# A change to a kernel

A Trainium2 kernel in raw Bass. Each change is traced through the code before it is run; then its result is given, and at the end why.

## The inputs

From the reference program:

~~~python
kernel_name = 'mk_adj_preln_d4_adj_r2_5cfa3b'
~~~

The reference program's inputs, by name, type and shape:

~~~text
x: float32 [8, 1024, 128]
adj: int32 [8, 1024, 1024]
L0_gnn_W: float32 [256, 128]
L0_gnn_b: float32 [128]
L1_gnn_W: float32 [128, 128]
L1_gnn_a: float32 [256, 1]
L2_gnn_W: float32 [128, 128]
L2_gnn_a: float32 [256, 1]
L3_gnn_Wq: float32 [128, 128]
L3_gnn_bq: float32 [128]
L3_gnn_Wk: float32 [128, 128]
L3_gnn_bk: float32 [128]
L3_gnn_Wv: float32 [128, 128]
L3_gnn_bv: float32 [128]
L3_gnn_Wo: float32 [128, 128]
L3_gnn_bo: float32 [128]
~~~

## The kernel

This version passes the check below. Parts that the changes do not touch are left out, as marked.

~~~python
import concourse.bass as bass
from concourse import mybir
from contextlib import ExitStack
F32 = mybir.dt.float32
BF16 = mybir.dt.bfloat16
FP8 = mybir.dt.float8e4
I32 = mybir.dt.int32
U32 = mybir.dt.uint32
ALU = mybir.AluOpType
ACT = mybir.ActivationFunctionType
AX = mybir.AxisListType.X
B, N, C = 8, 1024, 128
P = 128
T = N // P
HALF = N // 2
S = 25
ROUNDS = (S + 7) // 8
WB = 4
NW = N // WB
TOPS = 2 * ROUNDS - 1
# ... lines 21 to 44 left out
PIECES = 2 * ROUNDS + 2
# ... lines 46 to 50 left out
FIRST_TILES = (3, 0, 4, 1, 5, 2, 6, 7)
# ... lines 52 to 57 left out
    def __init__(self, sem, per, skip=0):
        self.sem, self.per, self.skip = sem, per, skip
    def of(self, g, n):
        return g * self.per + (n - self.skip)
# ... lines 62 to 65 left out
def is_first(g):
    return not not_first(g)
class Chain:
    def __init__(self, count, g, n=0):
        self.sem, self.count, self.g, self.n = count.sem, count, g, n
# ... lines 71 to 74 left out
def build(nc, x, adj, W0, b0, W1, a1, W2, a2, Wq, bq, Wk, bk, Wv, bv, Wo, bo, out):
    ctx = ExitStack()
    with ctx:
# ... lines 78 to 113 left out
        wtop = sb("wtop", [P, 2, 8 * ROUNDS])
        wint = sb("wint", [P, 2, 2, 8 * ROUNDS], I32)
        bits = sb("bits", [P, 2, 2, 8 * ROUNDS * WB], I32)
        key2 = sb("key2", [P, 2, 8 * ROUNDS * WB])
        vals = sb("vals", [P, 2, 8 * ROUNDS])
# ... lines 119 to 179 left out
        ps = ctx.enter_context(nc.psum_tensor("ps", [P, 8, HALF], F32))
# ... lines 181 to 187 left out
        def mbank(jt):
            return (ABANK, OUTB)[jt % 2]
        def spread_bank(sl, v):
            return ABANK if sl == 0 and v % 2 else OUTB
        ABANK = 7
        OUTB = 4
        MXB = 5
# ... lines 195 to 223 left out
        key_made = count("key_made", T)
# ... lines 225 to 228 left out
        abank_dve = count("abank_dve", T)
# ... lines 230 to 234 left out
        l0_full = count("l0_full", T)
# ... lines 236 to 306 left out
        def _(sp):
# ... lines 308 to 319 left out
            def load_x(g, par, done):
                if done is not None:
                    sp.wait_ge(abank_dve.sem, abank_dve.of(done, T))
                apart(sp)
                sp.dma_start(x0[:, par, :, :], x[g, :, :].rearrange("(t p) c -> p t c", p=P)).then_inc(x_loaded.sem, 16)
            def load_adj(g, t):
                if t >= 2:
                    sp.wait_ge(adjb_made.sem, adjb_made.of(g, t - 1))
                elif not_first(g):
                    sp.wait_ge(adjb_made.sem, adjb_made.before(g, T - 1 + t))
                apart(sp)
                rt = FIRST_TILES[t] if is_first(g) else t
# ... lines 332 to 335 left out
            def load_stacks(g):
# ... lines 337 to 340 left out
                for h in range(H):
                    for n, (side, part) in enumerate(PART_ORDER):
# ... lines 343 to 346 left out
                        elif h == 0:
                            sp.wait_ge(qk_dve.sem, qk_dve.of(g, (6, 8)[n - 4]))
                        elif h == 1 and n == 1:
# ... lines 350 to 380 left out
            def both(g, par, a, n):
                if n is not None:
# ... lines 383 to 387 left out
                if n is not None:
# ... lines 389 to 392 left out
                if n is not None:
# ... lines 394 to 399 left out
        def _(pool):
# ... lines 401 to 408 left out
            def gather(g, par):
                t0 = PICKED if is_first(g) else 0
                for t in range(t0, T):
                    slot = FIRST_TILES.index(t) if is_first(g) else t
                    pool.wait_ge(idx_ready.sem, idx_ready.of(g, slot + 1))
# ... lines 414 to 417 left out
                    elif not_first(g):
                        pool.wait_ge(rows_used.sem, rows_used.before(g, T - 1 + t))
                    apart(pool)
                    for k in range(S):
                        pool.indirect_dma_start(
                            out=rows[:, t % 2, k * C:(k + 1) * C], out_offset=None, in_=hscr[par][:, :],
                            in_offset=bass.IndirectOffsetOnAxis(ap=idx[:, par, slot, k:k + 1], axis=0),
                        ).then_inc(gathered[t % 2].sem, 16)
            def both(g, par, a, n):
                if a is not None:
# ... lines 428 to 430 left out
        def _(dve):
# ... lines 432 to 527 left out
            def make_key(g, t, bank):
                to = key[:, t // 2 % 2, t % 2, :]
                dve.wait_ge(words_full.sem, words_full.of(g, t + 1))
                V.scalar_tensor_tensor(out=to, in0=ps[:, bank, 0:NW], scalar=0.0, in1=wbase[:, :], op0=ALU.is_gt,
                                       op1=ALU.mult).then_inc(key_based.sem, 1)
                dve.wait_ge(key_based.sem, key_based.of(g, t + 1))
                V.tensor_tensor(to, to, ps[:, bank, 0:NW], ALU.add).then_inc(key_made.sem, 1)
            def eight_more(ch, top, keys, r, ready, width):
                for u in range(2):
                    if ready is None:
                        dve.wait_ge(ch.sem, ch.next())
                    else:
                        dve.wait_ge(key_made.sem, ready + u)
                    apart(dve)
                    V.max(top[:, u, 8 * r:8 * r + 8], keys[:, u, 0:width]).then_inc(ch.sem, 1)
                if r < ROUNDS - 1:
# ... lines 544 to 547 left out
            def list_top(g, q, r):
                if r == 0:
                    eight_more(Chain(list_steps, g, 2 * q * TK), wtop, key[:, q % 2, :, :], r, key_made.of(g, 2 * q + 1), NW)
# ... lines 551 to 561 left out
            def list_places(g, q):
                ch = Chain(list_steps, g, 2 * (q * TK + TOPS + 1))
                spread = lambda v: v.rearrange("p (w a) -> p w a", a=1).broadcast_to([P, 8 * ROUNDS, WB])
                along = lambda v: v.rearrange("p (a b) -> p a b", a=1).broadcast_to([P, 8 * ROUNDS, WB])
# ... lines 566 to 584 left out
            def list_piece(g, q, par, i):
                if i < ROUNDS:
                    list_top(g, q, i)
                elif i == ROUNDS:
                    list_ints(g, q)
                    list_places(g, q)
                elif i <= 2 * ROUNDS:
                    list_vals(g, q, i - ROUNDS - 1)
                else:
                    list_idx(g, q, par)
            def lists(g, q, par, i0=0, i1=PIECES):
                for i in range(i0, i1):
                    list_piece(g, q, par, i)
            def fold_rows(g, t, part):
# ... lines 599 to 603 left out
                elif part == 1:
# ... lines 605 to 608 left out
                else:
# ... lines 610 to 612 left out
                    if t >= (PICKED + 2 if is_first(g) else 2):
                        dve.wait_ge(aggT_full.sem, aggT_full.of(g, t - 1))
                    elif not_first(g):
                        dve.wait_ge(aggT_full.sem, aggT_full.before(g, T - 1 + t))
                    V.tensor_tensor(agg[:, t % 2, :], r[:, 0, :], r[:, 1, :], ALU.max).then_inc(rows_used.sem, 1)
            def reduce_rows(g, t):
                for part in range(3):
                    fold_rows(g, t, part)
            def finish_rows(g, t, par, place=None):
                dve.wait_ge(l0_full.sem, l0_full.of(g, (t if place is None else place) + 1))
                if t == 0 and not_first(g):
                    dve.wait_ge(x_taken.sem, x_taken.before(g, 1))
                V.scalar_tensor_tensor(out=xA[:, t, :], in0=ps[:, ABANK, P:2 * P], scalar=0.0, in1=x0[:, par, t, :],
                                       op0=ALU.max, op1=ALU.add).then_inc(abank_dve.sem, 1)
            def mark_empties(g, par):
# ... lines 628 to 630 left out
                if is_first(g):
# ... lines 632 to 645 left out
            def norm_rows_B(g, l):
                if l == 0:
                    dve.wait_ge(abank_dve.sem, abank_dve.of(g, T))
# ... lines 649 to 666 left out
            def add_max(g, l):
# ... lines 668 to 672 left out
                for t in range(T):
# ... lines 674 to 676 left out
                    V.tensor_tensor_reduce(out=junk_add[:, t % 2, :], in0=banks(MXB), in1=mb[:, t, :], scale=1.0,
# ... lines 678 to 696 left out
            def add_row(g, l):
                dve.wait_ge(c3_full.sem, c3_full.of(g, l + 1))
                V.tensor_copy(c3row[:, :], bankb(MXB)[0:3, :]).then_inc(c3row_ready.sem, 1)
            def add_logits(g, l, beside_tile):
                dve.wait_ge(ns_ready.sem, ns_ready.of(g, l + 1))
                for jt in range(T):
# ... lines 703 to 706 left out
                    elif n == 0 and not_first(g):
# ... lines 708 to 745 left out
            def qkv(g):
# ... lines 747 to 765 left out
                for n in range(2):
                    last = V.tensor_tensor(vaug[:, 4 * n:4 * n + 4, :, 0:D],
                                           ps[:, MXB + n, :].rearrange("p (t h d) -> p t h d", t=4, h=H),
                                           bvb[:, :].rearrange("p (a h d) -> p a h d", a=1, h=H).broadcast_to([P, 4, H, D]), ALU.add)
                last.then_inc(v_ready.sem, 1)
            def head_max(g, grp, middle):
                for hh in range(GH):
                    if hh == 1:
                        middle()
                    for t in range(T):
                        if grp == 0:
                            v = hh * T + t
                            dve.wait_ge(mx_full.sem, mx_full.of(g, v + 1))
                            apart(dve)
                            V.tensor_tensor_reduce(
                                out=junk_first[:, v % 2, :], in0=banks(2 * (v % 2)), in1=mb[:, t, :], scale=1.0,
                                scalar=-HUGE, op0=ALU.add, op1=ALU.max, accum_out=mxp[:, 0, hh, t:t + 1]).then_inc(mx_used.sem, 1)
                        else:
                            for n in range(2):
                                u = MX0 + (((grp - 1) * GH + hh) * T + t) * 2 + n
                                dve.wait_ge(mx_full.sem, mx_full.of(g, u + 1))
                                apart(dve)
                                V.tensor_tensor_reduce(
                                    out=junk[:, n * HALF:(n + 1) * HALF], in0=ps[:, MXB + n, :],
                                    in1=mb[:, t, n * HALF:(n + 1) * HALF], scale=1.0, scalar=-HUGE, op0=ALU.add,
                                    op1=ALU.max, accum_out=mxp[:, n, hh, t:t + 1]).then_inc(mx_used.sem, 1)
                ch = Chain(ch_m, g, 4 * grp)
                neg, r = mneg[:, 0, :, :], mneg[:, 1, :, :]
                dve.wait_ge(mx_used.sem, mx_used.of(g, MX0 + grp * GH * T * 2))
                V.tensor_tensor(neg, mxp[:, 0, :, :], mxp[:, 1 if grp else 0, :, :], ALU.max).then_inc(ch.sem, 1)
                dve.wait_ge(ch.sem, ch.next())
                V.tensor_scalar(m3[:, :, :, 0], neg, -1.0, None, ALU.mult).then_inc(ch.sem, 1)
                dve.wait_ge(ch.sem, ch.next())
                V.scalar_tensor_tensor(out=r, in0=neg, scalar=-1.0, in1=m3[:, :, :, 0], op0=ALU.mult, op1=ALU.subtract).then_inc(ch.sem, 1)
                dve.wait_ge(ch.sem, ch.next())
                V.tensor_copy(m3[:, :, :, 1], r).then_inc(ch.sem, 1)
                dve.wait_ge(ch.sem, ch.next())
                V.tensor_tensor(m3[:, :, :, 2], r, m3[:, :, :, 1], ALU.subtract).then_inc(m_ready.sem, 1)
            def normalise(g):
                ch = Chain(ch_o, g)
                by_tile = att.rearrange("p (i t h d) -> p i t h d", i=2, t=T // 2, h=H)
                for half in range(2):
                    dve.wait_ge(otr_full.sem, otr_full.of(g, half + 1))
                    den = banks(2 * half).rearrange("p (a d) -> p a d", d=D * 2)[:, :, D]
                    V.reciprocal(rdh[:, 2 * half:2 * half + 2, :, :].rearrange("p g t q -> p (g t q)"), den).then_inc(ch.sem, 1)
                    dve.wait_ge(ch.sem, ch.next())
                    for grp in range(2 * half, 2 * half + 2):
                        o = ps[:, grp, :].rearrange("p (t h i d) -> p t h i d", t=T // 2, h=GH, i=2)
                        rd = rdh[:, grp, :, :].rearrange("p t (h i a) -> p t h i a", h=GH, a=1)
                        for ih in range(2):
                            last = V.tensor_tensor(by_tile[:, ih, :, grp * GH:(grp + 1) * GH, :], o[:, :, :, ih, 0:D],
                                                   rd[:, :, :, ih, :].broadcast_to([P, T // 2, GH, D]), ALU.mult)
                    last.then_inc(att_ready.sem, 1)
            def last_residual(half, done):
                dve.wait_ge(y3_full.sem, done)
                for t in range(4 * half, 4 * half + 4):
                    last = V.scalar_tensor_tensor(out=xo[:, t, :], in0=banks(0)[:, t * C:(t + 1) * C],
                                                  scalar=nancol[:, t:t + 1], in1=xB[:, t, :], op0=ALU.add, op1=ALU.add)
                if half == 1:
                    last.then_inc(xo_ready.sem, 1)
            def stages(g, par, a, n):
                def beside(what, *args):
                    if a is not None:
                        what(a, *args)
# ... lines 830 to 865 stand in the diff
                add_max(g, 0)
                if not_first(g):
                    last_residual(0, y3_full.before(g, 1))
                add_row(g, 0)
                if not_first(g):
                    last_residual(1, y3_full.before(g, 2))
                if is_first(g):
                    beside(reduce_rows, 0)
                add_logits(g, 0, beside_first)
                ahead(make_key, 1, ABANK)
# ... lines 876 to 882 stand in the diff
                add_logits(g, 1, beside_second)
                ahead(lists, 0, par, T)
                ahead(make_key, 3, ABANK)
# ... lines 886 to 915 stand in the diff
                    last_residual(1, y3_full.of(g, 2))
            def first(a, n):
                def pair(g, q, par):
                    for u in range(2):
                        make_key(g, 2 * q + u, MXB + u)
                    lists(g, q, par)
                def rest_of_h():
                    dve.wait_ge(hp_act, 1)
                    V.tensor_tensor(hrest, hA[:, :, :], hp[:, 0, :].rearrange("p (t c) -> p t c", t=T), ALU.subtract).then_inc(hp_dve, 1)
                def low_of_h():
                    dve.wait_ge(hp_act, 2)
                    V.tensor_tensor(hp[:, 2, :].rearrange("p (t c) -> p t c", t=T), hrest,
                                    hp[:, 1, :].rearrange("p (t c) -> p t c", t=T), ALU.subtract).then_inc(hp_dve, 1)
                def compare(q):
                    if q >= CHUNKS * PICKED:
                        return
                    sl, c = divmod(q, CHUNKS)
                    w = min(8, S - 8 * c) * P
                    dve.wait_ge(spread_made, sl * QUADS + min(2 * c + 2, QUADS))
                    if q >= 2:
                        dve.wait_ge(picked_full, q - 1)
                    for jt in range(T):
                        V.tensor_scalar(onehot[:, q % 2, jt, 0:w], spread[:, 8 * c * P:8 * c * P + w], jcol[:, jt:jt + 1], None,
                                        ALU.is_equal).then_inc(hot_made, 1)
                def take_max(q):
                    sl, c = divmod(q, CHUNKS)
                    w = min(8, S - 8 * c) * P
                    got = banks(2 * (q % 2))[:, 0:w]
                    n = sl * (CHUNKS + 2) + c
                    dve.wait_ge(picked_full, q + 1)
                    if c == 0:
                        if sl >= 1:
                            dve.wait_ge(acc_done, sl)
                        V.tensor_scalar(acc, got, 0.0, None, ALU.max).then_inc(picked_used, 1)
# ... lines 950 to 955 left out
                        dve.wait_ge(acc_step, 2 * sl + 1)
                        V.tensor_tensor(acc[:, 0:2 * P], acc[:, 0:2 * P], acc[:, 2 * P:4 * P], ALU.max).then_inc(acc_step, 1)
                        dve.wait_ge(acc_step, 2 * sl + 2)
                        V.tensor_tensor(accT[:, sl, :], acc[:, 0:P], acc[:, P:2 * P], ALU.max).then_inc(acc_done, 1)
                norm_rows_A(a, 0)
                pair(a, 0, 0)
                rest_of_h()
                prepare_weights()
                low_of_h()
                compare(0)
                compare(1)
                pair(a, 1, 0)
                for sl in range(PICKED):
                    q = CHUNKS * sl
                    g, n_pair, par = (a, sl + 2, 0) if sl < 2 else (n, 0, 1)
                    if sl >= 1:
                        finish_rows(a, PICKED + sl - 1, 0, 2 * sl - 2)
                    take_max(q)
                    compare(q + 2)
                    make_key(g, 2 * n_pair, MXB)
                    make_key(g, 2 * n_pair + 1, MXB + 1)
                    lists(g, n_pair, par, 0, ROUNDS)
                    take_max(q + 1)
                    compare(q + 3)
                    lists(g, n_pair, par, ROUNDS)
                    if sl >= 1:
                        finish_rows(a, sl - 1, 0, 2 * sl - 1)
                    reduce_rows(a, PICKED + sl)
                    take_max(q + 2)
                    compare(q + 4)
                    if sl == 0:
                        norm_rows_A(n, 1)
                    take_max(q + 3)
                    compare(q + 5)
# ... lines 990 to 1003 stand in the diff
            A = act
            def norm_A(g, par, t):
                if t == 0:
                    act.wait_ge(ch_lnA.sem, ch_lnA.of(g, LN_STEPS))
                    if not_first(g):
                        act.wait_ge(hp_dve, 1)
                        act.wait_ge(h_stored.sem, h_stored.before(g, 16))
                        act.wait_ge(hTA_full.sem, hTA_full.before(g, 2))
                op = A.activation(hA[:, t, :], x0[:, par, t, :], ACT.Relu, bias=lnA[:, t, 11:12], scale=lnA[:, t, 9:10])
                if t == T - 1:
                    op.then_inc(hA_ready.sem, 1)
            def apply_B(g, l, tiles):
                for t in tiles:
                    last = A.activation(xn[:, t, :], (xA if l == 0 else xB)[:, t, :], ACT.Identity,
                                        bias=lnB[:, t, 11:12], scale=lnB[:, t, 9:10])
                last.then_inc(xn_ready.sem, 1)
            def apply_first(g, n):
                if n == 0:
                    act.wait_ge(ch_lnB.sem, ch_lnB.of(g, LN_STEPS))
                    if not_first(g):
                        act.wait_ge(otr_full.sem, otr_full.before(g, 1))
                apply_B(g, 0, range(4 * n, 4 * n + 4))
            def apply_high(g, l):
                act.wait_ge(ch_lnB.sem, ch_lnB.of(g, (l + 1) * LN_STEPS))
                act.wait_ge(hT_full.sem, hT_full.of(g, 2 * l))
                apply_B(g, l, range(4, T))
            def empties_row(g, bank):
                if not_first(g):
                    act.wait_ge(pv_full.sem, pv_full.before(g, 2 * len(ADD_TILES)))
                act.wait_ge(erow_full.sem, erow_full.of(g, 1))
                A.activation(erow[:, :], bankb(bank)[0:1, :], ACT.Copy)
                A.activation(erowb[:, :], bankb(bank)[0:1, :], ACT.Copy).then_inc(erow_ready.sem, 1)
            def adj_bits(g, t):
                act.wait_ge(adjk_loaded[t % 2].sem, adjk_loaded[t % 2].of(g, 16 * (t // 2 + 1)))
                if t >= 1:
                    act.wait_ge(adjT_full.sem, adjT_full.of(g, t))
                elif not_first(g):
                    act.wait_ge(adjT_full.sem, adjT_full.before(g, T))
                A.activation(adjb[:, :], adjk[:, t % 2, :], ACT.Copy).then_inc(adjb_made.sem, 1)
            def adj_T(g, t, bank):
# ... lines 1044 to 1046 left out
                elif not_first(g):
                    act.wait_ge(words_full.sem, words_full.before(g, T))
                A.activation(adjT[:, :], bankb(bank), ACT.Copy).then_inc(adjT_made.sem, 1)
            def evac_hA(g):
                for n in range(2):
# ... lines 1052 to 1055 left out
                    A.activation(hTA[:, n * HALF:(n + 1) * HALF], ps[:, ABANK, :], ACT.Copy).then_inc(abank_act.sem, 1)
            def evac_agg(g, t):
# ... lines 1058 to 1060 left out
                A.activation(aggT[:, :], ps[:, ABANK, 0:P], ACT.Copy).then_inc(abank_act.sem, 1)
# ... lines 1062 to 1068 left out
            def load_mask(g, t):
                if t >= 2:
                    act.wait_ge(mb_made.sem, mb_made.of(g, t - 1))
                elif not_first(g):
# ... lines 1073 to 1080 left out
            def take_x(g):
                act.wait_ge(abank_dve.sem, abank_dve.of(g, T))
# ... lines 1083 to 1142 left out
            def max_rows(g, grp):
                act.wait_ge(m3_full.sem, m3_full.of(g, grp + 1))
                for hh in range(GH):
                    A.activation(stackq[KQ:KS, grp * GH + hh, :], bankb(MXB)[32 * hh:32 * hh + 3, :],
# ... lines 1147 to 1162 left out
            def att_evac(g):
                act.wait_ge(attT_full.sem, attT_full.of(g, 1))
                A.activation(attT, banks(MXB), ACT.Copy).then_inc(attT_ready.sem, 1)
            def stages(g, par, a, n):
                def beside(what, *args):
                    if a is not None:
                        what(a, *args)
                def ahead(what, *args):
                    if n is not None:
                        what(n, *args)
                def bits_first(jt):
                    if jt == 1:
                        beside(evac_agg, 0)
                        take_x(g)
                    if jt == 0:
                        ahead(adj_bits, 0)
                    elif jt == 4:
                        ahead(adj_T, 0, ABANK)
                        ahead(adj_bits, 1)
                    elif jt == 7:
                        ahead(adj_T, 1, ABANK)
                def bits_second(jt):
                    if jt == 0:
                        ahead(adj_bits, 2)
                    elif jt == 3:
                        ahead(adj_T, 2, ABANK)
                    elif jt == 4:
                        ahead(adj_bits, 3)
                    elif jt == 7:
                        ahead(adj_T, 3, ABANK)
                    else:
                        for t in {1: (0, 1), 2: (2, 3), 5: (4, 5), 6: (6, 7)}[jt]:
                            ahead(norm_A, par, t)
                if is_first(g):
                    relu_T(g, 0)
                mask_T(g, 1)
                mask_T(g, 2)
                mask_T(g, 3)
                add_evac(g, 0)
                mask_T(g, 4)
                mask_T(g, 5)
                add_rows_evac(g, 0)
                mask_T(g, 6)
                mask_T(g, 7)
                beside(evac_hA)
                add_exp(g, 0, bits_first)
                beside(evac_agg, 1)
                add_elu(g)
                apply_high(g, 1)
# ... lines 1212 to 1231 stand in the diff
                        ahead(adj_T, t, ABANK)
                exps(g, 0, lambda half: bits_heads(4, half))
                max_rows(g, 1)
                exps(g, 1, lambda half: bits_heads(5, half))
                max_rows(g, 2)
                def late_masks(half):
                    bits_heads(6, half)
                    if half in (11, 13, 15):
                        beside(mask, (half - 11) // 2)
                    if half in (12, 14):
                        beside(load_mask, (half - 12) // 2 + 2)
# ... lines 1243 to 1248 stand in the diff
                        ahead(adj_T, 7, ABANK)
                    if half in (1, 3, 5, 7, 9):
                        beside(mask, (half - 1) // 2 + 3)
                    if half in (0, 2, 4, 6):
                        beside(load_mask, half // 2 + 4)
                exps(g, 3, masks)
                out_copy(g, 3)
                beside(apply_first, 0)
                beside(mask_T, 0)
                beside(apply_first, 1)
                att_evac(g)
                beside(relu_T, 0)
            def first(a, n):
                def tile(g, t):
                    adj_bits(g, t)
                    adj_T(g, t, MXB + t % 2)
                def diagonals(sl):
                    act.wait_ge(idx_ready.sem, idx_ready.of(a, PICKED_SLOT[sl] + 1))
                    A.activation(idxf[:, sl, :], idx[:, 0, PICKED_SLOT[sl], :].bitcast(I32), ACT.Copy).then_inc(idxf_made, 1)
                    act.wait_ge(idxf_made, sl + 1)
                    if sl >= 1:
                        act.wait_ge(spread_full, sl * QUADS)
                    for k in range(S):
                        op = A.activation(diag[:, k * P:(k + 1) * P], ident[:, :], ACT.Copy, scale=idxf[:, sl, k:k + 1])
                        if k % 4 == 3 or k == S - 1:
                            op.then_inc(diag_made, 1)
                def spread_out(sl, v0=0, v1=QUADS):
                    for v in range(v0, v1):
                        w = min(4, S - 4 * v) * P
                        act.wait_ge(spread_full, sl * QUADS + v + 1)
                        if sl >= 1:
                            act.wait_ge(hot_made, T * ((sl - 1) * CHUNKS + v // 2 + 1))
                        A.activation(spread[:, 4 * v * P:4 * v * P + w], ps[:, spread_bank(sl, v), 0:w], ACT.Copy).then_inc(spread_made, 1)
                def evac_first(t, place):
                    act.wait_ge(aggT_full.sem, aggT_full.of(a, t + 1))
                    if place >= 1:
                        act.wait_ge(l0_full.sem, l0_full.of(a, place))
                    A.activation(aggT[:, :], ps[:, ABANK, 0:P], ACT.Copy).then_inc(abank_act.sem, 1)
# ... lines 1287 to 1304 left out
                adj_T(a, 2, MXB)
# ... lines 1306 to 1309 left out
                for sl in range(PICKED):
# ... lines 1311 to 1315 left out
                    adj_T(g, t, MXB)
# ... lines 1317 to 1319 left out
                    adj_T(g, t + 1, MXB + 1)
# ... lines 1321 to 1333 left out
                empties_row(a, ABANK)
# ... lines 1335 to 1339 left out
        def _(pe):
# ... lines 1341 to 1352 left out
            def early_word_T(g, t):
                if t >= 2:
                    pe.wait_ge(key_made.sem, key_made.of(g, t - 1))
                elif not_first(g):
                    pe.wait_ge(key_made.sem, key_made.before(g, T - 1 + t))
                word_T(g, t, MXB + t % 2)
            def early_words(g, t):
                early_word_T(g, t)
                words(g, t, MXB + t % 2)
            def word_T_beside(g, t, a, done):
                if t >= 1:
                    pe.wait_ge(key_made.sem, key_made.of(g, t))
                pe.wait_ge(abank_dve.sem, abank_dve.of(a, done))
                word_T(g, t, ABANK)
# ... lines 1367 to 1384 left out
            def spread_in(sl, v):
# ... lines 1386 to 1389 left out
                elif v >= 2:
# ... lines 1391 to 1412 left out
            def first_out(g, t, place, sl=None):
                if sl is not None:
                    pe.wait_ge(acc_done, sl + 1)
                    pe.wait_ge(abank_dve.sem, abank_dve.of(g, place))
                else:
                    pe.wait_ge(abank_act.sem, abank_act.of(g, 3 + t))
                o = ps[:, ABANK, P:2 * P]
                M(o, hTA[:, t * P:(t + 1) * P], w0[:, 0, :], start=True, stop=False)
                M(o, aggT[:, :] if sl is None else accT[:, sl, :], w0[:, 1, :], start=False, stop=False)
                M(o, ones3[:, 0:P], brow3[:, 0, :], start=False, stop=True).then_inc(l0_full.sem, 1)
            def first_T(g, t, place):
# ... lines 1424 to 1426 left out
                else:
                    pe.wait_ge(abank_dve.sem, abank_dve.of(g, place))
                pe.transpose(ps[:, ABANK, 0:P], agg[:, t % 2, :], ident[:, :]).then_inc(aggT_full.sem, 1)
            def trans_hA(g, n):
# ... lines 1431 to 1434 left out
                else:
                    pe.wait_ge(abank_act.sem, abank_act.of(g, 1 + (PICKED if is_first(g) else 0)))
                for t in range(4 * n, 4 * n + 4):
                    last = pe.transpose(ps[:, ABANK, (t % 4) * P:(t % 4 + 1) * P], hA[:, t, :], ident[:, :])
                last.then_inc(hTA_full.sem, 1)
            def agg_T(g, t, lists_of=None, keys=0):
                if lists_of is not None:
                    pe.wait_ge(key_made.sem, key_made.of(lists_of, keys))
# ... lines 1443 to 1445 left out
                else:
                    pe.wait_ge(abank_dve.sem, abank_dve.of(g, t))
                pe.transpose(ps[:, ABANK, 0:P], agg[:, t % 2, :], ident[:, :]).then_inc(aggT_full.sem, 1)
            def agg_out(g, t):
                pe.wait_ge(abank_act.sem, abank_act.of(g, 3 + t))
                o = ps[:, ABANK, P:2 * P]
                M(o, hTA[:, t * P:(t + 1) * P], w0[:, 0, :], start=True, stop=False)
                M(o, aggT[:, :], w0[:, 1, :], start=False, stop=False)
                M(o, ones3[:, 0:P], brow3[:, 0, :], start=False, stop=True).then_inc(l0_full.sem, 1)
# ... lines 1455 to 1459 left out
            def mask_T(g, jt):
# ... lines 1461 to 1463 left out
                elif jt == 1:
# ... lines 1465 to 1477 left out
            def trans_x(g, l):
# ... lines 1479 to 1481 left out
                elif l == 1:
# ... lines 1483 to 1493 left out
            def add_rows(g, l):
                if l == 1:
                    pe.wait_ge(x_ready.sem, x_ready.of(g, 1))
                elif not_first(g):
                    pe.wait_ge(attT_ready.sem, attT_ready.before(g, 1))
                for n in range(2):
                    pe.wait_ge(hT_ready.sem, hT_ready.of(g, 2 * l + n + 1))
                    last = M(ps[:, MXB + n, :], wdst[l][:, :], hT[:, n * HALF:(n + 1) * HALF], start=True, stop=True)
# ... lines 1502 to 1524 left out
            def c_rows(g, l):
                pe.wait_ge(c_ready.sem, c_ready.of(g, l + 1))
                for t in range(T):
                    last = pe.transpose(bankb(MXB)[0:3, t * P:(t + 1) * P], c3[:, t, 0:3], identb[:, :])
                last.then_inc(c3_full.sem, 1)
            def add_attend(g, l, beside_tile):
# ... lines 1531 to 1556 left out
                else:
# ... lines 1558 to 1561 left out
                    keep_going(ABANK, 24, 2 * P)
# ... lines 1563 to 1565 left out
                else:
                    keep_going(MXB + 1, 3)
                pe.wait_ge(c3row_ready.sem, c3row_ready.of(g, l + 1))
                for jt in range(T):
                    if jt >= 2:
                        pe.wait_ge(z_ready.sem, z_ready.of(g, l * T + jt - 1))
                    elif l == 0 and jt == 1:
# ... lines 1573 to 1591 left out
            def qkv(g):
# ... lines 1593 to 1598 left out
                for t in range(T):
                    last = M(ps[:, MXB + t // 4, (t % 4) * P:(t % 4 + 1) * P], hT[:, t * P:(t + 1) * P], wT[:, 2, :],
                             start=True, stop=True)
                last.then_inc(v_full.sem, 1)
            def first_scores(g, beside_head):
                for h in range(GH):
# ... lines 1605 to 1607 left out
                    for t in range(T):
# ... lines 1609 to 1611 left out
                        elif v >= 2:
# ... lines 1613 to 1618 left out
            def next_scores(g, grp, v, beside_of):
# ... lines 1620 to 1627 left out
                if u == MX0 + 1 and beside_of is not None:
                    pe.wait_ge(erow_ready.sem, erow_ready.of(beside_of, 1))
                M(ps[:, MXB + n, :], stackq[0:KQ, h, t * P:(t + 1) * P], stackk[0:KQ, h, n * HALF:(n + 1) * HALF],
                  start=True, stop=True).then_inc(mx_full.sem, 1)
            def max_rows(g, grp):
# ... lines 1633 to 1635 left out
                for hh in range(GH):
                    for t in range(T):
                        last = pe.transpose(bankb(MXB)[32 * hh:32 * hh + 3, t * P:(t + 1) * P], m3[:, hh, t, 0:3],
                                            identb[:, :])
                last.then_inc(m3_full.sem, 1)
            def attend(g, grp, beside_slot):
                def scores(k, m, slot):
# ... lines 1643 to 1647 left out
                    for ih in range(2):
# ... lines 1649 to 1654 left out
                        beside_slot(slot + ih)
# ... lines 1656 to 1673 left out
            def project(g, beside_step):
                for half in range(2):
                    pe.wait_ge(out_evac.sem, out_evac.of(g, 2 * half + 2))
                    if half == 0:
                        pe.wait_ge(p_ready.sem, p_ready.of(g, NG * T * 2))
                    for grp in range(2 * half, 2 * half + 2):
                        for t in range(T // 2):
                            last = pe.transpose(ps[:, grp, t * P:(t + 1) * P], sums3[:, grp, t * P:(t + 1) * P], ident[:, :])
                    last.then_inc(otr_full.sem, 1)
                    if half == 1:
                        pe.wait_ge(att_ready.sem, att_ready.of(g, 1))
                        for n in range(2):
                            M(ps[:, n, :], ones3[:, 0:P], brow3[:, 1:2, :].broadcast_to([3, 4, C]),
                              start=True, stop=False)
                    beside_step(half)
                pe.wait_ge(att_ready.sem, att_ready.of(g, 2))
                pe.wait_ge(m3_ready.sem, m3_ready.of(g, H))
                for t in range(T):
                    last = pe.transpose(ps[:, MXB + t // 4, (t % 4) * P:(t % 4 + 1) * P], att[:, t * P:(t + 1) * P],
                                        ident[:, :])
                last.then_inc(attT_full.sem, 1)
            def out_project(g, half):
                if half == 0:
                    pe.wait_ge(attT_ready.sem, attT_ready.of(g, 1))
                for t in range(4 * half, 4 * half + 4):
                    o = ps[:, half, (t % 4) * P:(t % 4 + 1) * P]
                    last = M(o, attT[:, t * P:(t + 1) * P], wT[:, 3, :], start=False, stop=(t % 4 == 3))
                last.then_inc(y3_full.sem, 1)
            def stages(g, par, a, n):
                def beside(what, *args):
                    if a is not None:
                        what(a, *args)
                def ahead(what, *args):
                    if n is not None:
                        what(n, *args)
                if is_first(g):
# ... lines 1710 to 1715 stand in the diff
                mask_T(g, 4)
                if not_first(g):
                    out_project(g - 1, 1)
                mask_T(g, 5)
# ... lines 1720 to 1725 stand in the diff
                            beside(trans_hA, jt + 2)
                        elif jt == 1:
# ... lines 1728 to 1747 stand in the diff
                keep_going(3, 36)
                trans_x(g, 1)
                add_rows(g, 1)
# ... lines 1751 to 1764 stand in the diff
                max_rows(g, 0)
                keep_going(OUTB, 4)
                def maxima(grp, slot):
# ... lines 1768 to 1792 stand in the diff
                beside(mask_T, 1)
                beside(mask_T, 2)
                beside(add_rows, 0)
                beside(mask_T, 3)
                out_project(g, 0)
                if a is None:
                    out_project(g, 1)
            def first(a, n):
                for v in range(QUADS):
                    spread_in(0, v)
                early_words(a, 2)
                early_words(a, 3)
                trans_hA(a, 0)
                trans_hA(a, 1)
                for sl in range(PICKED):
                    g, t = (a, 6) if sl == 0 else (n, 2 * sl - 2)
                    q = CHUNKS * sl
                    def outs(i):
                        if sl >= 1 and i == 0:
                            first_out(a, PICKED + sl - 1, 2 * sl - 2)
                        if sl == 0 and i == 1:
                            early_word_T(a, 4)
                        if sl == 0 and i == 3:
                            words(a, 4, MXB)
                            early_word_T(a, 5)
                        if sl == 0 and i == 5:
                            words(a, 5, MXB + 1)
                    def lists_of(i):
                        if sl >= 1 and i == 3:
                            first_out(a, sl - 1, 2 * sl - 1, sl - 1)
                        if i == 5:
                            early_word_T(g, t)
                    def spreads(i):
                        if sl < PICKED - 1:
                            spread_in(sl + 1, i)
                        if i == 1:
                            words(g, t, MXB)
                            early_word_T(g, t + 1)
                        if i == 4:
                            words(g, t + 1, MXB + 1)
# ... lines 1833 to 1849 left out
                pe.wait_ge(abank_dve.sem, abank_dve.of(a, T))
                erow_T(a, ABANK)
# ... lines 1852 to 1868 left out
~~~

## The check

Each version is built for the chip and then run in the instruction-level simulator with its race detector on. The run must end, and the outputs must be finite and agree with the reference within bounds. A version can fail by a data race, a semaphore race, a deadlock, NaN or inf, wrong values, a read of memory that it has not written, or a refusal by the build. The simulator fills memory that was never written with NaN and refuses most reads of bytes that still belong to an earlier tile.

## Change 1, to the kernel above

~~~diff
--- before.py
+++ after.py
@@ -830,36 +830,31 @@
                 def ahead(what, *args):
                     if n is not None:
                         what(n, *args)
+                late = 1 if is_first(g) else 0
                 def beside_first(jt):
                     if jt == 0:
                         empties_nan(g)
                     elif jt == 1:
-                        if is_first(g):
-                            beside(fold_rows, 1, 0)
                         ahead(stats_A, par)
                     elif jt == 2:
-                        if is_first(g):
-                            beside(fold_rows, 1, 1)
-                        else:
-                            beside(lists, 3, 1 - par, ROUNDS + 2, ROUNDS + 4)
+                        beside(lists, 3, 1 - par, ROUNDS + 2, ROUNDS + 4)
                     elif jt == 3:
                         beside(finish_rows, 0, 1 - par)
-                        if is_first(g):
-                            beside(fold_rows, 1, 2)
-                        else:
-                            beside(lists, 3, 1 - par, ROUNDS + 4)
+                        beside(lists, 3, 1 - par, ROUNDS + 4)
                         ahead(scales_A)
                     elif jt == 4:
-                        beside(fold_rows, 2, 0)
+                        beside(fold_rows, 2 - late, 0)
                     elif jt == 5:
-                        beside(fold_rows, 2, 1)
+                        beside(fold_rows, 2 - late, 1)
                     elif jt == 6:
                         ahead(make_key, 0, ABANK)
                     else:
-                        beside(fold_rows, 2, 2)
+                        beside(fold_rows, 2 - late, 2)
                 def beside_second(jt):
-                    if jt == 1:
+                    if jt == 1 and not late:
                         beside(finish_rows, 2, 1 - par)
+                    if late and jt in (3, 5, 7):
+                        beside(fold_rows, 2, (jt - 3) // 2)
                     if jt == 5:
                         ahead(make_key, 2, ABANK)
                     ahead(list_piece, 0, par, jt)
@@ -876,7 +871,8 @@
                 add_out(g, 0)
                 norm_rows_B(g, 1)
                 apply_low(g, 1)
-                beside(reduce_rows, 3)
+                if not late:
+                    beside(reduce_rows, 3)
                 beside(finish_rows, 1, 1 - par)
                 add_max(g, 1)
                 add_row(g, 1)
@@ -886,30 +882,40 @@
                 add_out(g, 1)
                 norm_rows_B(g, 2)
                 apply_low(g, 2)
-                beside(reduce_rows, 4)
-                beside(finish_rows, 3, 1 - par)
+                beside(reduce_rows, 4 - late)
+                beside(finish_rows, 3 - late, 1 - par)
                 qkv(g)
                 beside(mark_empties, 1 - par)
                 ahead(lists, 1, par, 0, 2)
                 head_max(g, 0, lambda: None)
-                beside(finish_rows, 4, 1 - par)
-                beside(reduce_rows, 5)
-                head_max(g, 1, lambda: beside(finish_rows, 5, 1 - par))
+                beside(finish_rows, 4 - late, 1 - par)
+                beside(reduce_rows, 5 - late)
+                head_max(g, 1, lambda: beside(finish_rows, 5 - late, 1 - par))
                 ahead(lists, 1, par, 2, 4)
                 ahead(make_key, 4, ABANK)
-                beside(reduce_rows, 6)
-                head_max(g, 2, lambda: beside(finish_rows, 6, 1 - par))
+                beside(reduce_rows, 6 - late)
+                head_max(g, 2, lambda: beside(finish_rows, 6 - late, 1 - par))
                 ahead(make_key, 5, ABANK)
-                beside(reduce_rows, 7)
-                head_max(g, 3, lambda: beside(finish_rows, 7, 1 - par))
+                beside(reduce_rows, 7 - late)
+                head_max(g, 3, lambda: beside(finish_rows, 7 - late, 1 - par))
                 ahead(make_key, 6, ABANK)
                 ahead(lists, 1, par, 4)
-                ahead(lists, 2, par)
-                ahead(reduce_rows, 0)
-                ahead(make_key, 7, ABANK)
-                beside(norm_rows_B, 0)
-                ahead(lists, 3, par, 0, ROUNDS + 2)
-                normalise(g)
+                if late:
+                    beside(reduce_rows, T - 1)
+                    ahead(lists, 2, par)
+                    ahead(make_key, 7, ABANK)
+                    beside(finish_rows, T - 1, 1 - par)
+                    beside(norm_rows_B, 0)
+                    ahead(lists, 3, par, 0, ROUNDS + 2)
+                    normalise(g)
+                    ahead(reduce_rows, 0)
+                else:
+                    ahead(lists, 2, par)
+                    ahead(reduce_rows, 0)
+                    ahead(make_key, 7, ABANK)
+                    beside(norm_rows_B, 0)
+                    ahead(lists, 3, par, 0, ROUNDS + 2)
+                    normalise(g)
                 ahead(reduce_rows, 1)
                 if a is None:
                     last_residual(0, y3_full.of(g, 1))
@@ -990,14 +996,16 @@
                 finish_rows(a, 2 * PICKED - 1, 0, 2 * PICKED - 2)
                 finish_rows(a, PICKED - 1, 0, 2 * PICKED - 1)
                 pair(n, 1, 1)
-                pair(n, 2, 1)
                 reduce_rows(a, 2 * PICKED)
                 finish_rows(a, 2 * PICKED, 0)
-                pair(n, 3, 1)
+                pair(n, 2, 1)
                 reduce_rows(a, T - 1)
                 finish_rows(a, T - 1, 0)
                 mark_empties(a, 0)
                 norm_rows_B(a, 0)
+                make_key(n, T - 2, MXB)
+                make_key(n, T - 1, MXB + 1)
+                lists(n, 3, 1, 0, ROUNDS + 2)
             graphs(dve, first, stages)
         @block.scalar
         def _(act):
@@ -1212,20 +1220,22 @@
                 relu_T(g, 1)
                 add_evac(g, 1)
                 add_rows_evac(g, 1)
-                beside(evac_agg, 2)
+                late = 1 if is_first(g) else 0
+                if not late:
+                    beside(evac_agg, 2)
                 add_exp(g, 1, bits_second)
-                beside(evac_agg, 3)
+                beside(evac_agg, 3 - late)
                 apply_high(g, 2)
                 relu_T(g, 2)
                 qk_evac(g)
                 beside(load_mask, 0)
                 beside(load_mask, 1)
-                beside(evac_agg, 4)
+                beside(evac_agg, 4 - late)
                 beside(empties_row, MXB + 1)
                 max_rows(g, 0)
                 def bits_heads(t, half):
                     if half == 3:
-                        beside(evac_agg, t + 1)
+                        beside(evac_agg, t + 1 - late)
                     if half == 6:
                         ahead(adj_bits, t)
                     if half == 12:
@@ -1243,6 +1253,8 @@
                 exps(g, 2, late_masks)
                 max_rows(g, 3)
                 def masks(half):
+                    if half == 12 and late:
+                        beside(evac_agg, T - 1)
                     if half == 0:
                         ahead(adj_bits, 7)
                     if half == 6:
@@ -1710,6 +1722,7 @@
                     trans_x(g, 0)
                     mask_T(g, 1)
                     mask_T(g, 2)
+                    pe.wait_ge(key_made.sem, key_made.of(a, T))
                     add_rows(g, 0)
                     mask_T(g, 3)
                 add_proj(g, 0)
@@ -1720,6 +1733,7 @@
                 add_sources(g, 0)
                 mask_T(g, 6)
                 mask_T(g, 7)
+                late = 1 if is_first(g) else 0
                 def listed(q, jt):
                     if q == 0:
                         if jt < 0:
@@ -1728,20 +1742,20 @@
                             beside(agg_T, 0)
                         elif jt == 2:
                             beside(agg_out, 0)
-                    elif jt == -1:
+                    elif jt == -1 and not late:
                         beside(agg_out, 2)
                     if jt == 4 - 2 * q:
-                        ahead(word_T_beside, 2 * q, a, 2 * q + 1)
+                        ahead(word_T_beside, 2 * q, a, 2 * q + 1 - (late and q))
                     if jt == 5 - q:
                         ahead(words, 2 * q, ABANK)
                     if jt == 6:
-                        ahead(word_T_beside, 2 * q + 1, a, 2 * q + 1)
+                        ahead(word_T_beside, 2 * q + 1, a, 2 * q + 1 - (late and q))
                     if jt == T:
                         ahead(words, 2 * q + 1, ABANK)
                 def empties(a, g):
                     pe.wait_ge(v_ready.sem, v_ready.of(g, 1))
                     erow_T(a, MXB + 1)
-                    agg_out(a, 4)
+                    agg_out(a, 4 - late)
                 add_attend(g, 0, lambda jt: listed(0, jt))
                 beside(agg_T, 1, n, 2)
                 beside(agg_out, 1)
@@ -1751,14 +1765,15 @@
                 add_proj(g, 1)
                 add_sources(g, 1)
                 add_colsum(g)
-                beside(agg_T, 2)
+                if not late:
+                    beside(agg_T, 2)
                 add_attend(g, 1, lambda jt: listed(1, jt))
-                beside(agg_T, 3, n, 4)
-                beside(agg_out, 3)
+                beside(agg_T, 3 - late, n, 4)
+                beside(agg_out, 3 - late)
                 keep_going(3, 28)
                 trans_x(g, 2)
                 qkv(g)
-                beside(agg_T, 4)
+                beside(agg_T, 4 - late)
                 keep_going(OUTB, 26)
                 first_scores(g, lambda: beside(empties, g))
                 keep_going(OUTB, 10)
@@ -1768,25 +1783,31 @@
                     if slot < GH * T * 2:
                         next_scores(g, grp + 1, slot, a)
                     if slot == 4:
-                        beside(agg_T, 5 + grp, n, 4 + grp)
+                        beside(agg_T, 5 + grp - late, n, 4 + grp)
                     if slot == 12:
-                        beside(agg_out, 5 + grp)
+                        beside(agg_out, 5 + grp - late)
                     if slot == 24:
-                        ahead(word_T_beside, 4 + grp, a, 6 + grp)
+                        ahead(word_T_beside, 4 + grp, a, 6 + grp - late)
                     if slot == 34:
                         ahead(words, 4 + grp, ABANK)
                 for grp in range(NG - 1):
                     attend(g, grp, lambda slot: maxima(grp, slot))
                 def turns(slot):
                     if slot == 8:
-                        ahead(word_T_beside, 7, a, T)
+                        ahead(word_T_beside, 7, a, T - late)
                     if slot == 20:
                         ahead(words, 7, ABANK)
+                    if slot == 28 and late:
+                        beside(agg_T, T - 1, n, T)
+                    if slot == 36 and late:
+                        beside(agg_out, T - 1)
                 attend(g, NG - 1, turns)
                 def first_mask(half):
                     if half == 0:
                         if n is not None:
                             pe.wait_ge(key_made.sem, key_made.of(n, T))
+                        if a is not None:
+                            pe.wait_ge(abank_dve.sem, abank_dve.of(a, T))
                         beside(mask_T, 0)
                 project(g, first_mask)
                 beside(trans_x, 0)
~~~

### Trace

1. The diff, hunk by hunk.
- DVE `beside_first`/`beside_second`: the first stage (`late = 1`) folds tile 1 at jt 4, 5, 7 and tile 2 in the second layer at jt 3, 5, 7. The tail of `lists(3)` of `a` now runs at jt 2 and 3 for every g. Touched, among others: rows, agg, list scratch.
- DVE rest of `stages`: the reduce/finish tile numbers drop by one when late. Tile T-1 is reduced after list 1 and finished after `make_key 7`.
- DVE `first`: `reduce_rows(a,6)` and its finish move ahead of `pair(n,2,1)`. `pair(n,3,1)` becomes two `make_key`s plus `lists(..., 0, ROUNDS + 2)` after `norm_rows_B`.
- ACT: `evac_agg` indices drop by one when late, and a last one sits at half 12 of group 3.
- PE first block: a new wait on `key_made.of(a, T)` before `add_rows`.
- PE `listed`, `empties`, `maxima`, `turns`: `agg_T`/`agg_out` drop by one, `done` values drop by one, slots 28 and 36 are new, and `first_mask` gains a wait on `abank_dve`.

2. Tile counts. With g = 0, a = 1, n = 2, the DVE order of reduces is 0 (before `add_logits(g,0)`), 1 (jt 4, 5, 7), 2 (second layer), 3, 4, 5, 6, 7. The order of finishes is 0 (jt 3), 1 (before `add_max(g,1)`), 2 (before qkv), 3 (after `head_max 0`), 4, 5, 6 (middles), 7. Each occurs once. ACT has `evac_agg` 0, 1, then 2 after `add_exp(g,1)`, 3 before `empties_row`, 4, 5, 6 at half 3 of groups 0 to 2 (`t + 1 - late`, t = 4, 5, 6), and 7 at half 12. PE has `agg_T` 0, 1, 2 after the second attend, 3 after qkv, 4 to 6 at slot 4, and 7 at slot 28. All three streams hold 0..7 once, so the indexed counts agree.

3. Can the second layer hang? `late and q` is 0 for q = 0 and 1 for q = 1. `word_T_beside(2, a, 2)` waits for two finishes. `finish_rows(1)` precedes `add_max(g,1)` and needs only `agg_out(1)`, issued before `trans_x(g,1)`. `word_T_beside(3, a, 2)` at jt 6 also needs key_made 3, from `make_key 2` at DVE jt 5, whose words are issued at PE jt 4. `agg_T(2, n, 4)` waits for `make_key 3`, directly after the DVE layer. `fold_rows(2, 2)` waits for `aggT_full.of(g, 1)`, long done. No cycle.

4. Middle trip, group 0. `agg_T(4, n, 4)` waits for abank_dve 4, that is `finish_rows(3)`, after `head_max(g, 0)`. Its `agg_out(3)` is in `empties`, inside `first_scores`, and its `evac_agg(3)` precedes `empties_row`. `agg_out(4)` at slot 12 follows `evac_agg(4)` at half 3. `word_T_beside(4, a, 5)` needs `finish_rows(4)`, in the middle of `head_max 1`. Group 2 ends with `word_T_beside(6, a, 7)`, which `finish_rows(6)` in `head_max 3` releases. ABANK alternates as before, one tile lower.

5. Last trip. `turns`: slot 8 waits for key_made 7 and abank_dve 7; both come from DVE before `lists 2`. Slot 20 issues words 7, DVE runs `make_key 7`, and slot 28 `agg_T(7, n, 8)` waits for that key; reduce 7 was already issued ahead. ACT half 12 evacuates and slot 36 does `agg_out(7)`. Then `finish_rows(7)` meets l0_full 8 before `normalise`. The added `abank_dve.of(a, T)` orders ABANK before `mask_T 0`, and its finish does not depend on `project`. Does ACT half 12 block PE before slot 28, and does slot 36 exist? `attend` beyond its head is left out. Slot 34 is used already, with `if slot < GH * T * 2` (32) guarding, so slots run past 32; slot 36 itself cannot be confirmed. This stays the largest uncertainty.

6. ABANK reads between `agg_T` calls. `agg_out(7)` waits for abank_act 10, that is two `evac_hA` plus eight `evac_agg`. That matches eight calls.

7. `first`, DVE reorder. Could PE now sit on a word wait while DVE waits for tile 6's output? Early words 4 and 5 need only key_made 3 and 4, supplied by `pair(n, 1, 1)`, before the moved finish. Words 6 and 7 need key_made 5 and 6, from `pair(n, 2, 1)`, before `finish_rows(a, T - 1)`. A hang needs PE to issue words 6 ahead of tile 6's output. That tail is left out. The order words 4, 5, tile 6, words 6, 7, tile 7 works with both the old and new DVE orders.

8. MXB after the move. `make_key(n, 6)` and `(n, 7)` now read banks 5 and 6 late, while PE enters stage 0. `mask_T` uses banks 7 and 4 by `mbank`. `trans_x` precedes the new wait; is it on bank 5 or 6? Its body is hidden. In steady state `beside(trans_x, 0)` follows attT in MXB, and of the two only `add_rows` waits for `attT_ready`, which points to other banks. `add_rows` writes `ps[:, MXB + n, :]`, and the new line `pe.wait_ge(key_made.sem, key_made.of(a, T))` precedes it. The second instruction of `make_key`, the `tensor_tensor`, carries that increment, so both bank reads are over. The Trainium skill's PSUM page makes overlap of two engines on a bank an error; this wait removes it for `add_rows`. DVE's keys need only words issued in PE's `first`, so the wait is satisfiable.

9. Split list 3. Pieces 0..ROUNDS+1 run in `first`, the rest at jt 2 and 3. `1 - par` is 1 for g = 0, matching the par 1 in `first`. `PIECES = 2 * ROUNDS + 2` is 10: 0..5, then 6, 7, then 8, 9. All ten run once, in order on `list_steps`, before n's list 0. `key[:, 1]` is rewritten by `make_key(n, 2)` only in the second layer. Pool's gather of tiles 6 and 7 waits on `idx_ready`, and reduce 6 is far later.

10. Next buffers. `reduce_rows` 0 of n comes after `normalise`; its aggT_full.before 7 is met by group 2. Its gather into rows slot 0 needs rows_used 7, met by reduce 6. `load_x` waits for `abank_dve.of(done, T)`, now later. Its place on SP against `load_adj(n, 7)` is left out.

11. The printed lines show matched counts and acyclic waits. The riskiest new access is the late MXB key read, closed against `add_rows` by the new key_made wait. The residual risk is a hang around slot 36 or half 12. A pass is expected.

Verdict before the run: it passes the check (chance of passing: 70 in 100).

### Result

The version failed with a data race.

~~~text
PsumBankConflict: PSUM bank conflict (core 0): PE WRITE(ps) and the earlier DVE READ(ps) both use PSUM bank 7, partitions 0-31, and nothing orders them: the earlier instruction is DVE instruction #752 and engine PE is only synchronized with DVE instructions through #751.
Prior Instruction I-6241 : DVE TensorScalarPtr wait:S[l0_full]>=10 out=[dt.float32@xA_set+128:[[1024, 128], [1, 128]]] in=[dt.float32@ps_set+3712:[[4096, 128], [1, 128]], 0, dt.float32@x0_set+1152:[[2048, 128], [1, 128]]] op0=AluOpType.max reverse0=False op1=AluOpType.add reverse1=False apply_transpose=False is_tensor_scalar_addr=False is_scalar_tensor_tensor=True is_tensor_tensor_scan=False negate_second_output=False  update:S[abank_dve]++1
Current Instruction I-19772 :  PE Matmult out=[dt.float32@ps_set+3840:[[4096, 128], [1, 256]]] in=[dt.bfloat16@identb_set:[[128, 128], [0, 2], [1, 128]], dt.bfloat16@onesb_set:[[128, 128], [1, 128]]] start_tensor_calc=True stop_tensor_calc=True tile_size=(128, 128) tile_position=(0, 0) 
  Fi
~~~

## Trying a fix

The message, cut after "Fi", names bank 7. The DVE reader starts at 3712 = 7 * 512 + 128 and waits for `l0_full` 10 = 8 + 2: it is `finish_rows` of graph 1, tile 1. PE writes 256 columns from 3840 = 7 * 512 + 256, matching `keep_going(ABANK, 24, 2 * P)` in `add_attend`, likely its second-layer branch. Before the change, `agg_T(a, 2)` came just before `add_attend(g, 1)` and waited for `abank_dve.of(a, 2)`, exactly that finish. `if not late:` removed this wait with the transpose. `word_T_beside(2, a, 2)` waits for it only at jt 2, after the filler. A repair can supply the wait for two finishes before the attend. An `elif` beside the skipped transpose does so and keeps the tiles shifted. Later printed `agg_T` calls keep their own waits.

~~~diff
--- before.py
+++ after.py
@@ -1768,4 +1768,6 @@
                 if not late:
                     beside(agg_T, 2)
+                elif a is not None:
+                    pe.wait_ge(abank_dve.sem, abank_dve.of(a, 2))
                 add_attend(g, 1, lambda jt: listed(1, jt))
                 beside(agg_T, 3 - late, n, 4)
~~~

The second increment of `abank_dve` for graph 1 belongs to the named reader, so the filler now follows it. `finish_rows(1)` stands before `add_max(g, 1)` and needs `agg_out(1)`, which PE issued earlier, so the wait closes no cycle and changes no count. What remains are faults the race may have hidden: the late `agg_T` at slot 28 against ACT half 12, whether slot 36 exists, and left-out users of the banks. These keep the chance moderate. Chance of passing: 74 in 100.

The patched version passed the check.

The run confirms that the missing wait was the race and that slots 28 and 36 cause no failure; the patched version was not run on a chip. The patch cures the fault: PE now issues the attend after the reader's increment. It gives up overlap between `finish_rows(1)` and the start of `add_attend`, whose first lines are left out. A wait directly before the filler would also do. That the filler is in the second-layer branch was guessed at left-out lines, and marked likely.

## Why change 1 failed

The deciding rule is in the message and in the Trainium skill's PSUM page: a TensorE write and a VectorE read must not overlap in one bank and quadrant, even at disjoint columns. Before the change, the `else` branch of `agg_T` protected these lines with `pe.wait_ge(abank_dve.sem, abank_dve.of(g, t))`. On a chip, an overlap would raise a collision error and mostly corrupt the read (not run).

The trace in hindsight. Step 3 missed the race. It examined the second layer only for a hang and closed with "No cycle." It found `word_T_beside(2, a, 2)` satisfiable but never asked what PE writes to ABANK before jt 2. Step 4's "ABANK alternates as before, one tile lower" holds for the head groups it treats. No step made that comparison for the front of the second layer, from which a transpose and its wait had gone. No step listed the waits that go with the skipped `beside(agg_T, 2)` and `beside(agg_out, 2)`, nor visited `keep_going(ABANK, 24, 2 * P)`. The `else` branch of `agg_T` and that filler call are both printed and would have raised the suspicion before the run.

Step 3 also placed `make_key 3` directly after the DVE layer; `ahead(lists, 0, par, T)` comes between. Step 4 says group 2 ends with `word_T_beside(6, a, 7)`, but `words` follows at slot 34. Step 11 named the MXB key read as the riskiest access, which was the wrong bank. The slot 36 doubt did not materialise, since the patched version passed with it.

To carry over. When a change moves or skips a call that carries a wait on a PSUM bank's reader, such as a PE transpose, list that wait and check every later access to the bank, read or write, by the engine that waited and by any engine ordered after the reader only through it, filler matmuls included, up to the next wait that covers the same reader.
